# Small-table lookup moved from fp32 to bf16 matmuls, with the tables split on chip into three bf16 parts

A Trainium2 kernel in raw Bass, reviewed for correctness before it was run.

## The reference

~~~python
import numpy as np
import jax
import jax.numpy as jnp
def _softmax(x, axis=-1):
    return jax.nn.softmax(x, axis=axis)
def _gelu(x):
    return jax.nn.gelu(x, approximate=True)
def _silu(x):
    return jax.nn.silu(x)
def _sigmoid(x):
    return jax.nn.sigmoid(x)
def _layernorm(x, axis=-1, eps=1e-05):
    m = jnp.mean(x, axis=axis, keepdims=True)
    v = jnp.var(x, axis=axis, keepdims=True)
    return (x - m) / jnp.sqrt(v + eps)
def _scatter_add(tgt, idx, src, axis=0):
    return tgt.at[idx].add(src)
def _segment_sum(src, seg, n):
    return jax.ops.segment_sum(src, seg, n)
kernel_name = 'mk_dlrm_tower_d1_rec_r8_f0e18f'
def setup_inputs(seed: int=0):
    np.random.seed(seed)
    _w = jnp.asarray
    def _rec_inputs():
        import jax
        import jax.numpy as jnp
        _tk = jax.random.key(seed)
        dense_ctx = jax.random.normal(jax.random.fold_in(_tk, 190), (512, 16), jnp.float32)
        ids = jnp.stack([jax.random.randint(jax.random.fold_in(_tk, 200 + f), (512,), 0, v, jnp.int32) for f, v in enumerate([1250, 125000, 125000, 125000, 12500, 125000, 1000, 1250, 125000, 1000, 1000, 125000, 1250, 1250, 1250, 125000, 1000, 1000, 12500, 125000, 125000, 1250, 1250, 12500, 1250, 12500, 1000, 1000, 1000, 1250, 1250, 125000, 1250, 1250, 12500, 12500, 125000, 125000, 1250, 1000, 125000, 12500, 1000, 12500, 1000, 125000, 12500, 1250, 1250, 12500])], axis=1)
        tbl_0 = 0.05 * jax.random.normal(jax.random.fold_in(_tk, 500 + 0), (1250, 16), jnp.float32)
        tbl_1 = 0.05 * jax.random.normal(jax.random.fold_in(_tk, 500 + 1), (125000, 16), jnp.float32)
        tbl_2 = 0.05 * jax.random.normal(jax.random.fold_in(_tk, 500 + 2), (125000, 16), jnp.float32)
        tbl_3 = 0.05 * jax.random.normal(jax.random.fold_in(_tk, 500 + 3), (125000, 16), jnp.float32)
        tbl_4 = 0.05 * jax.random.normal(jax.random.fold_in(_tk, 500 + 4), (12500, 16), jnp.float32)
        tbl_5 = 0.05 * jax.random.normal(jax.random.fold_in(_tk, 500 + 5), (125000, 16), jnp.float32)
        tbl_6 = 0.05 * jax.random.normal(jax.random.fold_in(_tk, 500 + 6), (1000, 16), jnp.float32)
        tbl_7 = 0.05 * jax.random.normal(jax.random.fold_in(_tk, 500 + 7), (1250, 16), jnp.float32)
        tbl_8 = 0.05 * jax.random.normal(jax.random.fold_in(_tk, 500 + 8), (125000, 16), jnp.float32)
        tbl_9 = 0.05 * jax.random.normal(jax.random.fold_in(_tk, 500 + 9), (1000, 16), jnp.float32)
        tbl_10 = 0.05 * jax.random.normal(jax.random.fold_in(_tk, 500 + 10), (1000, 16), jnp.float32)
        tbl_11 = 0.05 * jax.random.normal(jax.random.fold_in(_tk, 500 + 11), (125000, 16), jnp.float32)
        tbl_12 = 0.05 * jax.random.normal(jax.random.fold_in(_tk, 500 + 12), (1250, 16), jnp.float32)
        tbl_13 = 0.05 * jax.random.normal(jax.random.fold_in(_tk, 500 + 13), (1250, 16), jnp.float32)
        tbl_14 = 0.05 * jax.random.normal(jax.random.fold_in(_tk, 500 + 14), (1250, 16), jnp.float32)
        tbl_15 = 0.05 * jax.random.normal(jax.random.fold_in(_tk, 500 + 15), (125000, 16), jnp.float32)
        tbl_16 = 0.05 * jax.random.normal(jax.random.fold_in(_tk, 500 + 16), (1000, 16), jnp.float32)
        tbl_17 = 0.05 * jax.random.normal(jax.random.fold_in(_tk, 500 + 17), (1000, 16), jnp.float32)
        tbl_18 = 0.05 * jax.random.normal(jax.random.fold_in(_tk, 500 + 18), (12500, 16), jnp.float32)
        tbl_19 = 0.05 * jax.random.normal(jax.random.fold_in(_tk, 500 + 19), (125000, 16), jnp.float32)
        tbl_20 = 0.05 * jax.random.normal(jax.random.fold_in(_tk, 500 + 20), (125000, 16), jnp.float32)
        tbl_21 = 0.05 * jax.random.normal(jax.random.fold_in(_tk, 500 + 21), (1250, 16), jnp.float32)
        tbl_22 = 0.05 * jax.random.normal(jax.random.fold_in(_tk, 500 + 22), (1250, 16), jnp.float32)
        tbl_23 = 0.05 * jax.random.normal(jax.random.fold_in(_tk, 500 + 23), (12500, 16), jnp.float32)
        tbl_24 = 0.05 * jax.random.normal(jax.random.fold_in(_tk, 500 + 24), (1250, 16), jnp.float32)
        tbl_25 = 0.05 * jax.random.normal(jax.random.fold_in(_tk, 500 + 25), (12500, 16), jnp.float32)
        tbl_26 = 0.05 * jax.random.normal(jax.random.fold_in(_tk, 500 + 26), (1000, 16), jnp.float32)
        tbl_27 = 0.05 * jax.random.normal(jax.random.fold_in(_tk, 500 + 27), (1000, 16), jnp.float32)
        tbl_28 = 0.05 * jax.random.normal(jax.random.fold_in(_tk, 500 + 28), (1000, 16), jnp.float32)
        tbl_29 = 0.05 * jax.random.normal(jax.random.fold_in(_tk, 500 + 29), (1250, 16), jnp.float32)
        tbl_30 = 0.05 * jax.random.normal(jax.random.fold_in(_tk, 500 + 30), (1250, 16), jnp.float32)
        tbl_31 = 0.05 * jax.random.normal(jax.random.fold_in(_tk, 500 + 31), (125000, 16), jnp.float32)
        tbl_32 = 0.05 * jax.random.normal(jax.random.fold_in(_tk, 500 + 32), (1250, 16), jnp.float32)
        tbl_33 = 0.05 * jax.random.normal(jax.random.fold_in(_tk, 500 + 33), (1250, 16), jnp.float32)
        tbl_34 = 0.05 * jax.random.normal(jax.random.fold_in(_tk, 500 + 34), (12500, 16), jnp.float32)
        tbl_35 = 0.05 * jax.random.normal(jax.random.fold_in(_tk, 500 + 35), (12500, 16), jnp.float32)
        tbl_36 = 0.05 * jax.random.normal(jax.random.fold_in(_tk, 500 + 36), (125000, 16), jnp.float32)
        tbl_37 = 0.05 * jax.random.normal(jax.random.fold_in(_tk, 500 + 37), (125000, 16), jnp.float32)
        tbl_38 = 0.05 * jax.random.normal(jax.random.fold_in(_tk, 500 + 38), (1250, 16), jnp.float32)
        tbl_39 = 0.05 * jax.random.normal(jax.random.fold_in(_tk, 500 + 39), (1000, 16), jnp.float32)
        tbl_40 = 0.05 * jax.random.normal(jax.random.fold_in(_tk, 500 + 40), (125000, 16), jnp.float32)
        tbl_41 = 0.05 * jax.random.normal(jax.random.fold_in(_tk, 500 + 41), (12500, 16), jnp.float32)
        tbl_42 = 0.05 * jax.random.normal(jax.random.fold_in(_tk, 500 + 42), (1000, 16), jnp.float32)
        tbl_43 = 0.05 * jax.random.normal(jax.random.fold_in(_tk, 500 + 43), (12500, 16), jnp.float32)
        tbl_44 = 0.05 * jax.random.normal(jax.random.fold_in(_tk, 500 + 44), (1000, 16), jnp.float32)
        tbl_45 = 0.05 * jax.random.normal(jax.random.fold_in(_tk, 500 + 45), (125000, 16), jnp.float32)
        tbl_46 = 0.05 * jax.random.normal(jax.random.fold_in(_tk, 500 + 46), (12500, 16), jnp.float32)
        tbl_47 = 0.05 * jax.random.normal(jax.random.fold_in(_tk, 500 + 47), (1250, 16), jnp.float32)
        tbl_48 = 0.05 * jax.random.normal(jax.random.fold_in(_tk, 500 + 48), (1250, 16), jnp.float32)
        tbl_49 = 0.05 * jax.random.normal(jax.random.fold_in(_tk, 500 + 49), (12500, 16), jnp.float32)
        _rk = jax.random.fold_in(_tk, 7)
        W_top1 = 0.0283866 * jax.random.normal(jax.random.fold_in(_tk, 801), (1241, 512), jnp.float32)
        W_top2 = 0.0441942 * jax.random.normal(jax.random.fold_in(_tk, 802), (512, 256), jnp.float32)
        W_top3 = 0.0625 * jax.random.normal(jax.random.fold_in(_tk, 803), (256, 1), jnp.float32)
        b_top1 = jnp.zeros((512,), jnp.float32)
        b_top2 = jnp.zeros((256,), jnp.float32)
        return (dense_ctx, ids, tbl_0, tbl_1, tbl_2, tbl_3, tbl_4, tbl_5, tbl_6, tbl_7, tbl_8, tbl_9, tbl_10, tbl_11, tbl_12, tbl_13, tbl_14, tbl_15, tbl_16, tbl_17, tbl_18, tbl_19, tbl_20, tbl_21, tbl_22, tbl_23, tbl_24, tbl_25, tbl_26, tbl_27, tbl_28, tbl_29, tbl_30, tbl_31, tbl_32, tbl_33, tbl_34, tbl_35, tbl_36, tbl_37, tbl_38, tbl_39, tbl_40, tbl_41, tbl_42, tbl_43, tbl_44, tbl_45, tbl_46, tbl_47, tbl_48, tbl_49, W_top1, b_top1, W_top2, b_top2, W_top3)
    dense_ctx, ids, tbl_0, tbl_1, tbl_2, tbl_3, tbl_4, tbl_5, tbl_6, tbl_7, tbl_8, tbl_9, tbl_10, tbl_11, tbl_12, tbl_13, tbl_14, tbl_15, tbl_16, tbl_17, tbl_18, tbl_19, tbl_20, tbl_21, tbl_22, tbl_23, tbl_24, tbl_25, tbl_26, tbl_27, tbl_28, tbl_29, tbl_30, tbl_31, tbl_32, tbl_33, tbl_34, tbl_35, tbl_36, tbl_37, tbl_38, tbl_39, tbl_40, tbl_41, tbl_42, tbl_43, tbl_44, tbl_45, tbl_46, tbl_47, tbl_48, tbl_49, W_top1, b_top1, W_top2, b_top2, W_top3 = _rec_inputs()
    def _L0_rec_setup():
        import jax, jax.numpy as jnp
        import numpy as np
        _NUM_FIELDS = 50
        _I_IDX, _J_IDX = np.triu_indices(_NUM_FIELDS, k=1)
        key = jax.random.key(seed)
        x = jax.random.normal(key, (2048, _NUM_FIELDS, 16), dtype=jnp.float32)
        return {'x': x}
    _L0_rec_all = _L0_rec_setup()
    _L0_rec_in = {k: v for k, v in _L0_rec_all.items() if k in ()}
    del _L0_rec_all
    return {'dense_ctx': dense_ctx, 'ids': ids, 'tbl_0': tbl_0, 'tbl_1': tbl_1, 'tbl_2': tbl_2, 'tbl_3': tbl_3, 'tbl_4': tbl_4, 'tbl_5': tbl_5, 'tbl_6': tbl_6, 'tbl_7': tbl_7, 'tbl_8': tbl_8, 'tbl_9': tbl_9, 'tbl_10': tbl_10, 'tbl_11': tbl_11, 'tbl_12': tbl_12, 'tbl_13': tbl_13, 'tbl_14': tbl_14, 'tbl_15': tbl_15, 'tbl_16': tbl_16, 'tbl_17': tbl_17, 'tbl_18': tbl_18, 'tbl_19': tbl_19, 'tbl_20': tbl_20, 'tbl_21': tbl_21, 'tbl_22': tbl_22, 'tbl_23': tbl_23, 'tbl_24': tbl_24, 'tbl_25': tbl_25, 'tbl_26': tbl_26, 'tbl_27': tbl_27, 'tbl_28': tbl_28, 'tbl_29': tbl_29, 'tbl_30': tbl_30, 'tbl_31': tbl_31, 'tbl_32': tbl_32, 'tbl_33': tbl_33, 'tbl_34': tbl_34, 'tbl_35': tbl_35, 'tbl_36': tbl_36, 'tbl_37': tbl_37, 'tbl_38': tbl_38, 'tbl_39': tbl_39, 'tbl_40': tbl_40, 'tbl_41': tbl_41, 'tbl_42': tbl_42, 'tbl_43': tbl_43, 'tbl_44': tbl_44, 'tbl_45': tbl_45, 'tbl_46': tbl_46, 'tbl_47': tbl_47, 'tbl_48': tbl_48, 'tbl_49': tbl_49, 'W_top1': W_top1, 'b_top1': b_top1, 'W_top2': W_top2, 'b_top2': b_top2, 'W_top3': W_top3}
def reference(dense_ctx, ids, tbl_0, tbl_1, tbl_2, tbl_3, tbl_4, tbl_5, tbl_6, tbl_7, tbl_8, tbl_9, tbl_10, tbl_11, tbl_12, tbl_13, tbl_14, tbl_15, tbl_16, tbl_17, tbl_18, tbl_19, tbl_20, tbl_21, tbl_22, tbl_23, tbl_24, tbl_25, tbl_26, tbl_27, tbl_28, tbl_29, tbl_30, tbl_31, tbl_32, tbl_33, tbl_34, tbl_35, tbl_36, tbl_37, tbl_38, tbl_39, tbl_40, tbl_41, tbl_42, tbl_43, tbl_44, tbl_45, tbl_46, tbl_47, tbl_48, tbl_49, W_top1, b_top1, W_top2, b_top2, W_top3):
    import jax
    import jax.numpy as jnp
    def _L0_rec_ref(x):
        import jax, jax.numpy as jnp
        import numpy as np
        _NUM_FIELDS = 50
        _I_IDX, _J_IDX = np.triu_indices(_NUM_FIELDS, k=1)
        gram = jnp.einsum('bid,bjd->bij', x, x)
        return gram[:, _I_IDX, _J_IDX]
    e = jnp.stack([tbl_0[ids[:, 0]], tbl_1[ids[:, 1]], tbl_2[ids[:, 2]], tbl_3[ids[:, 3]], tbl_4[ids[:, 4]], tbl_5[ids[:, 5]], tbl_6[ids[:, 6]], tbl_7[ids[:, 7]], tbl_8[ids[:, 8]], tbl_9[ids[:, 9]], tbl_10[ids[:, 10]], tbl_11[ids[:, 11]], tbl_12[ids[:, 12]], tbl_13[ids[:, 13]], tbl_14[ids[:, 14]], tbl_15[ids[:, 15]], tbl_16[ids[:, 16]], tbl_17[ids[:, 17]], tbl_18[ids[:, 18]], tbl_19[ids[:, 19]], tbl_20[ids[:, 20]], tbl_21[ids[:, 21]], tbl_22[ids[:, 22]], tbl_23[ids[:, 23]], tbl_24[ids[:, 24]], tbl_25[ids[:, 25]], tbl_26[ids[:, 26]], tbl_27[ids[:, 27]], tbl_28[ids[:, 28]], tbl_29[ids[:, 29]], tbl_30[ids[:, 30]], tbl_31[ids[:, 31]], tbl_32[ids[:, 32]], tbl_33[ids[:, 33]], tbl_34[ids[:, 34]], tbl_35[ids[:, 35]], tbl_36[ids[:, 36]], tbl_37[ids[:, 37]], tbl_38[ids[:, 38]], tbl_39[ids[:, 39]], tbl_40[ids[:, 40]], tbl_41[ids[:, 41]], tbl_42[ids[:, 42]], tbl_43[ids[:, 43]], tbl_44[ids[:, 44]], tbl_45[ids[:, 45]], tbl_46[ids[:, 46]], tbl_47[ids[:, 47]], tbl_48[ids[:, 48]], tbl_49[ids[:, 49]]], axis=1)
    z = _L0_rec_ref(e)
    z = z.reshape(z.shape[0], -1)
    h = jnp.concatenate([z, dense_ctx], axis=1)
    h = jnp.maximum(h @ W_top1 + b_top1, 0.0)
    h = jnp.maximum(h @ W_top2 + b_top2, 0.0)
    y = h @ W_top3
    return y
_drawn_inputs = setup_inputs
def setup_inputs(seed=0):
    import zlib
    import numpy as np
    out = dict(_drawn_inputs(seed))
    spreads = {'b_top1': (0.0, 0.1), 'b_top2': (0.0, 0.1)}
    factors = {'tbl_0': 5.47,
     'tbl_1': 4.897,
     'tbl_2': 4.37,
     'tbl_3': 4.44,
     'tbl_4': 4.58,
     'tbl_5': 4.837,
     'tbl_6': 4.315,
     'tbl_7': 4.59,
     'tbl_8': 4.895,
     'tbl_9': 4.638,
     'tbl_10': 4.604,
     'tbl_11': 4.541,
     'tbl_12': 4.307,
     'tbl_13': 4.873,
     'tbl_14': 4.717,
     'tbl_15': 4.489,
     'tbl_16': 4.89,
     'tbl_17': 4.095,
     'tbl_18': 4.721,
     'tbl_19': 5.069,
     'tbl_20': 4.494,
     'tbl_21': 4.711,
     'tbl_22': 4.774,
     'tbl_23': 5.031,
     'tbl_24': 4.527,
     'tbl_25': 4.565,
     'tbl_26': 4.634,
     'tbl_27': 5.207,
     'tbl_28': 4.58,
     'tbl_29': 4.836,
     'tbl_30': 4.932,
     'tbl_31': 5.642,
     'tbl_32': 5.038,
     'tbl_33': 4.625,
     'tbl_34': 5.383,
     'tbl_35': 4.492,
     'tbl_36': 4.617,
     'tbl_37': 4.506,
     'tbl_38': 4.659,
     'tbl_39': 4.278,
     'tbl_40': 4.789,
     'tbl_41': 5.145,
     'tbl_42': 4.726,
     'tbl_43': 4.671,
     'tbl_44': 4.854,
     'tbl_45': 4.564,
     'tbl_46': 4.642,
     'tbl_47': 4.179,
     'tbl_48': 4.746,
     'tbl_49': 4.822}
    for name, (base, spread) in spreads.items():
        noise = np.random.default_rng([zlib.crc32(name.encode()), seed]).standard_normal(out[name].shape)
        drawn = base * np.exp(spread * noise) if base else spread * noise
        out[name] = jnp.asarray(drawn.astype(out[name].dtype))
    for name, factor in factors.items():
        out[name] = (out[name] * factor).astype(out[name].dtype)
    return out
~~~

## The kernel before

This version passed the check below.

~~~python
import itertools
from contextlib import ExitStack
import numpy as np
import concourse.bass as bass
from concourse import mybir
P = 128
B = 512
TILES = B // P
F = 50
D = 16
ROWS = [1250, 125000, 125000, 125000, 12500, 125000, 1000, 1250, 125000, 1000, 1000, 125000, 1250,
        1250, 1250, 125000, 1000, 1000, 12500, 125000, 125000, 1250, 1250, 12500, 1250, 12500, 1000,
        1000, 1000, 1250, 1250, 125000, 1250, 1250, 12500, 12500, 125000, 125000, 1250, 1000, 125000,
        12500, 1000, 12500, 1000, 125000, 12500, 1250, 1250, 12500]
R = 10
SMALL = [f for f in range(F) if ROWS[f] <= R * P]
LARGE = [f for f in range(F) if ROWS[f] > R * P]
SLOTS = SMALL + LARGE
NS = len(SMALL)
NL = len(LARGE)
H1 = 512
H2 = 256
Q = 4
QP = P // Q
HALF = QP // 2
SEG = 64
WIDE = F - 1 - QP
CH = WIDE
JU = HALF // 2
UNITS = 2 * (Q // 2)
BC = 4
SC = 3
AHEAD = 3
LAG = 2
LEAD = [0, 5, 5, 6]
NBC = -(-NS // BC)
NSC = -(-NS // SC)
ROUND = 1.5 * 2 ** 23
TABLE_PARTS = [(0, 2 * SC), (2 * SC, 5 * SC), (5 * SC, NS)]
def field_groups(size):
    return [(a, min(a + size, NS)) for a in range(0, NS, size)]
def broadcasts_sent(n):
    if n == 0:
        return 0
    t, u = divmod(n - 1, NSC)
    return min(NBC * TILES, NBC * t + -(-field_groups(SC)[u][1] // BC) + AHEAD)
def selections_sent(t, u):
    return min(NSC * TILES, NSC * (t + 2) + NSC * (u + 1) // UNITS)
def build_tower(nc, ids, ids_t, ctx_t, small, w1, w2, b2, w3, ident_in, iota_in, out, *tables):
    f32 = mybir.dt.float32
    bf16 = mybir.dt.bfloat16
    i32 = mybir.dt.int32
    ALU = mybir.AluOpType
    ACT = mybir.ActivationFunctionType
    AX = mybir.AxisListType
    ctx = ExitStack()
    with ctx:
        def sb(name, shape, dt=f32):
            return ctx.enter_context(nc.sbuf_tensor(name, shape, dt))
        def ps(name, shape):
            return ctx.enter_context(nc.psum_tensor(name, shape, f32))
        def sem(name):
            return ctx.enter_context(nc.semaphore(name))
        ids_sb = sb("ids_sb", [P, TILES, F], i32)
        ids_t_sb = sb("ids_t_sb", [NS, B], i32)
        ident = sb("ident", [P, P])
        iota = sb("iota", [P, 2 + R])
        table = sb("table", [P, NS, R * D])
        w1_sb = sb("w1_sb", [P, CH, H1])
        w2_sb = sb("w2_sb", [P, H1 // P, H2])
        b2_sb = sb("b2_sb", [1, H2])
        w3_sb = sb("w3_sb", [P, H2])
        select = sb("select", [NS, NS, P], bf16)
        quot_f = sb("quot_f", [NS, B])
        quot_t = sb("quot_t", [NS, B], bf16)
        quot = sb("quot", [P, TILES, NS])
        rem = sb("rem", [P, TILES, NS])
        mask = sb("mask", [P, TILES, NS, R])
        onehot = sb("onehot", [P, 2, NS, P])
        square = sb("square", [P, BC * P])
        picked = sb("picked", [P, 3, SC, D, R])
        zeros = sb("zeros", [P, D])
        emb = sb("emb", [P, TILES, F, 2 * D])
        cols = sb("cols", [P, 2, QP, F])
        z = sb("z", [P, 2, CH, P])
        ones = sb("ones", [1, P])
        h1 = sb("h1", [P, H1])
        h1t = sb("h1t", [P, H1 // P, P])
        h2w = sb("h2w", [P, H2])
        y = sb("y", [P, TILES])
        gram = ps("gram", [P, Q, 512])
        p1 = ps("p1", [P, H1])
        pt = ps("pt", [P, H1 // P, P])
        psm = ps("psm", [P, 2, 512])
        ids_loaded = sem("ids_loaded")
        ids_t_loaded = sem("ids_t_loaded")
        consts_loaded = sem("consts_loaded")
        tables_loaded = [sem(f"tables_loaded{n}") for n in range(len(TABLE_PARTS))]
        w1_loaded = sem("w1_loaded")
        w2_loaded = sem("w2_loaded")
        ctx_loaded = [sem(f"ctx_loaded{i}") for i in range(2)]
        gathered = [sem(f"gathered{t}") for t in range(TILES)]
        select_ready = sem("select_ready")
        quot_ready = sem("quot_ready")
        z_cleared = sem("z_cleared")
        bcast_made = sem("bcast_made")
        bcast_used = sem("bcast_used")
        onehot_ready = sem("onehot_ready")
        rows_made = sem("rows_made")
        rows_used = sem("rows_used")
        folded = sem("folded")
        zeros_ready = sem("zeros_ready")
        padded = sem("padded")
        z_padded = sem("z_padded")
        cols_ready = sem("cols_ready")
        gram_made = sem("gram_made")
        z_low = sem("z_low")
        z_high = sem("z_high")
        z_used = sem("z_used")
        h1_ready = sem("h1_ready")
        h1t_made = sem("h1t_made")
        h1t_ready = sem("h1t_ready")
        p2_made = sem("p2_made")
        p2_used = sem("p2_used")
        y_ready = sem("y_ready")
        stored = sem("stored")
        act_step = sem("act_step")
        dve_step = sem("dve_step")
        block = ctx.enter_context(nc.Block())
        sums = [p1[:], psm[:, 1, :]]
        pt_flat = pt[:].rearrange("p k b -> p (k b)")
        def copy_unit(copy, t, u, h):
            r, qp = divmod(u, Q // 2)
            base = SEG * h
            zt = z[:, t % 2, :, :].rearrange("p c (q j) -> p q j c", q=Q)
            j0 = HALF * h + JU * r
            q = slice(2 * qp, 2 * qp + 2)
            g = gram[:, q, 0:JU * (F - 1)].rearrange("p q (j y) -> p q j y", j=JU)
            copy(zt[0:F, q, j0:j0 + JU, 0:WIDE], g[base:base + F, :, :, QP:QP + WIDE])
            copy(zt[SEG:SEG + QP, q, j0:j0 + JU, 0:QP // 2], g[base:base + QP, :, :, 0:QP:2])
            return copy(zt[SEG + QP:P, q, j0:j0 + JU, 0:QP // 2], g[base:base + QP, :, :, 1:QP:2])
        @block.sync
        def _(sp):
            sp.dma_start(ids_sb[:], ids).then_inc(ids_loaded, 16)
            sp.dma_start(ids_t_sb[:], ids_t).then_inc(ids_t_loaded, 16)
            sp.dma_start(iota[:], iota_in).then_inc(consts_loaded, 16)
            sp.dma_start(ident[:], ident_in).then_inc(consts_loaded, 16)
            for n, (a, b) in enumerate(TABLE_PARTS):
                sp.dma_start(table[:, a:b, :], small.rearrange("p (s c) -> p s c", s=NS)[:, a:b, :]
                             ).then_inc(tables_loaded[n], 16)
            sp.dma_start(w1_sb[:], w1.rearrange("p (c n) -> p c n", c=CH)).then_inc(w1_loaded, 16)
            sp.dma_start(w2_sb[:], w2.rearrange("(k p) n -> p k n", p=P)).then_inc(w2_loaded, 16)
            sp.dma_start(b2_sb[:], b2).then_inc(w2_loaded, 16)
            sp.dma_start(w3_sb[:], w3.to_broadcast([P, H2])).then_inc(w2_loaded, 16)
            sp.wait_ge(z_cleared, 1)
            for t in range(TILES):
                if t >= 2:
                    sp.wait_ge(z_used, t - 1)
                sp.dma_start(z[SEG:SEG + D, t % 2, CH - 1, :], ctx_t[:, t, :]).then_inc(ctx_loaded[t % 2], 16)
            sp.wait_ge(y_ready, TILES)
            sp.dma_start(out.rearrange("(p t) o -> p (t o)", t=TILES), y[:]).then_inc(stored, 16)
            sp.wait_ge(stored, 16)
        @block.gpsimd
        def _(pool):
            pool.wait_ge(ids_loaded, 16)
            for t in range(TILES):
                for s in range(NS, F):
                    nc.gpsimd.indirect_dma_start(
                        emb[:, t, s, 0:D], None, tables[s - NS],
                        bass.IndirectOffsetOnAxis(ap=ids_sb[:, t, s:s + 1], axis=0),
                    ).then_inc(gathered[t], 16)
        @block.scalar
        def _(act):
            act.wait_ge(consts_loaded, 32)
            nc.scalar.activation(select[:], ident[0:NS, 0:NS].unsqueeze(2).to_broadcast([NS, NS, P]),
                                 ACT.Copy).then_inc(select_ready, 1)
            def onehots(t):
                groups = field_groups(BC)
                for u, (a, b) in enumerate(groups):
                    n = NBC * t + u
                    act.wait_ge(bcast_made, n + 1)
                    if n >= 1:
                        act.wait_ge(onehot_ready, n)
                    nc.scalar.activation(square[:, 0:(b - a) * P], pt_flat[:, 0:(b - a) * P], ACT.Square,
                                         bias=iota[:, 1 + R:2 + R]).then_inc(bcast_used, 1)
                    if t >= 2 and u == 0:
                        act.wait_ge(rows_made, NSC * (t - 1))
                    act.wait_ge(bcast_used, n + 1)
                    nc.scalar.activation(onehot[:, t % 2, a:b, :],
                                         square[:, 0:(b - a) * P].rearrange("p (f b) -> p f b", b=P),
                                         ACT.Relu, bias=1.0, scale=-1.0).then_inc(onehot_ready, 1)
                    yield
            def pad(t):
                nc.scalar.copy(emb[:, t, :, D:], zeros[:].unsqueeze(1).to_broadcast([P, F, D])).then_inc(padded, 1)
            def clear(n):
                zb, c0 = n % 2, CH // 2 * (n // 2)
                c1 = CH if n // 2 else CH // 2
                nc.scalar.copy(z[QP:SEG, zb, c0:c1, :], zeros[QP:SEG].unsqueeze(1).to_broadcast([QP, (c1 - c0) * P // D, D])
                               ).then_inc(z_padded, 1)
            def hidden(t):
                act.wait_ge(z_used, t + 1)
                if t >= 1:
                    act.wait_ge(h1t_made, t)
                nc.scalar.activation(h1[:], sums[t % 2], ACT.Relu).then_inc(h1_ready, 1)
                act.wait_ge(h1t_made, t + 1)
                if t >= 1:
                    act.wait_ge(p2_made, t)
                nc.scalar.copy(h1t[:], pt[:]).then_inc(h1t_ready, 1)
            units = itertools.chain.from_iterable(onehots(t) for t in range(TILES))
            act.wait_ge(zeros_ready, 1)
            for n in range(broadcasts_sent(2 * NSC)):
                next(units)
                if n >= NBC - 1 and n % 2 == 0 and (n - NBC + 1) // 2 < TILES:
                    pad((n - NBC + 1) // 2)
                elif n >= NBC and n % 2:
                    clear((n - NBC) // 2)
            for t in range(TILES):
                if t >= 2:
                    hidden(t - 2)
                act.wait_ge(z_padded, 4)
                for u in range(UNITS):
                    before = selections_sent(t, u - 1) if u else selections_sent(t - 1, UNITS - 1)
                    for _ in range(broadcasts_sent(selections_sent(t, u)) - broadcasts_sent(before)):
                        next(units)
                    act.wait_ge(gram_made, UNITS * t + u + 1)
                    copy_unit(nc.scalar.copy, t, u, 0).then_inc(z_low, 1)
            hidden(TILES - 2)
            hidden(TILES - 1)
        @block.vector
        def _(dve):
            steps = [0]
            def step(ins):
                steps[0] += 1
                ins.then_inc(dve_step, 1)
                dve.wait_ge(dve_step, steps[0])
            nc.vector.memset(zeros[:], 0.0).then_inc(zeros_ready, 1)
            nc.vector.memset(ones[:], 1.0)
            step(nc.vector.memset(z[SEG:P, :, CH - 1, :], 0.0))
            nc.vector.memset(z[SEG + QP:SEG + QP + 1, :, CH - 1, :], 1.0).then_inc(z_cleared, 1)
            dve.wait_ge(ids_t_loaded, 16)
            step(nc.vector.tensor_scalar(quot_f[:], ids_t_sb[:], -(R - 1) / 2, 1.0 / R, ALU.add, ALU.mult))
            nc.vector.tensor_scalar(quot_t[:], quot_f[:], ROUND, -ROUND, ALU.add, ALU.add).then_inc(quot_ready, 1)
            dve.wait_ge(ids_loaded, 16)
            step(nc.vector.tensor_scalar(quot[:], ids_sb[:, :, 0:NS], -(R - 1) / 2, 1.0 / R, ALU.add, ALU.mult))
            step(nc.vector.tensor_scalar(quot[:], quot[:], ROUND, -ROUND, ALU.add, ALU.add))
            step(nc.vector.scalar_tensor_tensor(rem[:], quot[:], -float(R), ids_sb[:, :, 0:NS],
                                                ALU.mult, ALU.add))
            dve.wait_ge(consts_loaded, 32)
            for t in range(TILES):
                ins = nc.vector.tensor_tensor(mask[:, t], rem[:, t].unsqueeze(2).to_broadcast([P, NS, R]),
                                              iota[:, 1:1 + R].unsqueeze(1).to_broadcast([P, NS, R]),
                                              ALU.is_equal)
            step(ins)
            def fold(t, u):
                m = NSC * t + u
                a, b = field_groups(SC)[u]
                dve.wait_ge(rows_used, m + 1)
                nc.vector.tensor_reduce(emb[:, t, a:b, 0:D], picked[:, m % 3, 0:b - a], AX.X,
                                        ALU.add).then_inc(folded, 1)
            def small_tables(t):
                groups = field_groups(SC)
                for u in range(NSC):
                    m = NSC * t + u
                    a, b = groups[u]
                    k = b - a
                    dve.wait_ge(rows_made, m + 1)
                    if m >= 3:
                        dve.wait_ge(folded, m - 2)
                    nc.vector.tensor_tensor(picked[:, m % 3, 0:k],
                                            psm[:, m % 2, 0:k * R * D].rearrange("p (f r d) -> p f d r", r=R, d=D),
                                            mask[:, t, a:b, :].unsqueeze(2).to_broadcast([P, k, D, R]),
                                            ALU.mult).then_inc(rows_used, 1)
                    if u >= 1:
                        fold(t, u - 1)
                    yield
                fold(t, NSC - 1)
            def columns(t, a, b):
                return nc.vector.transpose(cols[:, t % 2, :, a:b].rearrange("p j s -> p s j"), emb[:, t, a:b, :])
            def last_layer(t):
                if t == 0:
                    dve.wait_ge(w2_loaded, 48)
                dve.wait_ge(p2_made, t + 1)
                nc.vector.scalar_tensor_tensor(h2w[:], psm[:, 0, 0:H2], 0.0, w3_sb[:], ALU.max, ALU.mult,
                                               accum_out=y[:, t:t + 1]).then_inc(y_ready, 1)
            def all_columns(t):
                dve.wait_ge(folded, NSC * (t + 1))
                dve.wait_ge(padded, t + 1)
                columns(t, 0, NS)
                dve.wait_ge(gathered[t], 16 * NL)
                columns(t, NS, F).then_inc(cols_ready, 1)
            for _ in small_tables(0):
                pass
            for u, _ in enumerate(small_tables(1)):
                if u == NSC - 4:
                    all_columns(0)
            for t in range(TILES):
                small = small_tables(t + 2) if t + 2 < TILES else iter(())
                if t >= 2:
                    dve.wait_ge(gram_made, UNITS * (t - 1))
                if t >= 1:
                    all_columns(t)
                if t >= 2:
                    last_layer(t - 2)
                dve.wait_ge(z_padded, 4)
                for u in range(UNITS):
                    for _ in range(NSC * (u + 1) // UNITS - NSC * u // UNITS):
                        next(small, None)
                    dve.wait_ge(gram_made, UNITS * t + u + 1)
                    copy_unit(nc.vector.tensor_copy, t, u, 1).then_inc(z_high, 1)
                for _ in small:
                    pass
            last_layer(TILES - 2)
            last_layer(TILES - 1)
        @block.tensor
        def _(pe):
            def broadcast_steps():
                for n in range(NBC * TILES):
                    t = n // NBC
                    a, b = field_groups(BC)[n % NBC]
                    if n >= 1:
                        pe.wait_ge(bcast_used, n)
                    for f in range(a, b):
                        ins = nc.tensor.matmul(pt[:, f - a, :], select[:, f, :], quot_t[:, P * t:P * (t + 1)],
                                               start=True, stop=True)
                    ins.then_inc(bcast_made, 1)
                    yield
            broadcasts = broadcast_steps()
            def small_steps(t):
                for u, (a, b) in enumerate(field_groups(SC)):
                    m = NSC * t + u
                    for _ in range(broadcasts_sent(m + 1) - broadcasts_sent(m)):
                        next(broadcasts)
                    if m >= 2:
                        pe.wait_ge(rows_used, m - 1)
                    pe.wait_ge(onehot_ready, NBC * t + -(-b // BC))
                    for n, part in enumerate(TABLE_PARTS):
                        if t == 0 and a == part[0]:
                            pe.wait_ge(tables_loaded[n], 16)
                    for f in range(a, b):
                        k = ROWS[SLOTS[f]] // R
                        ins = nc.tensor.matmul(psm[:, m % 2, (f - a) * R * D:(f - a + 1) * R * D],
                                               onehot[0:k, t % 2, f, :], table[0:k, f, :],
                                               start=True, stop=True)
                    ins.then_inc(rows_made, 1)
                    yield
            def first_layer(t):
                pe.wait_ge(z_low, UNITS * (t + 1))
                pe.wait_ge(z_high, UNITS * (t + 1))
                pe.wait_ge(ctx_loaded[t % 2], 16 * (t // 2 + 1))
                if t == 0:
                    pe.wait_ge(w1_loaded, 16)
                elif t == 1:
                    pe.wait_ge(rows_used, NSC * TILES)
                else:
                    pe.wait_ge(h1_ready, t - 1)
                for c in range(CH):
                    ins = nc.tensor.matmul(sums[t % 2], z[:, t % 2, c, :], w1_sb[:, c, :],
                                           start=(c == 0), stop=(c == CH - 1))
                    if c == CH - 1:
                        ins.then_inc(z_used, 1)
                    yield
            def transpose_hidden(t):
                pe.wait_ge(h1_ready, t + 1)
                if t >= 1:
                    pe.wait_ge(h1t_ready, t)
                else:
                    pe.wait_ge(bcast_used, NBC * TILES)
                for k in range(H1 // P):
                    ins = nc.tensor.transpose(pt[:, k, :], h1[:, P * k:P * (k + 1)], ident[:])
                ins.then_inc(h1t_made, 1)
            def second_layer(t):
                if t == 0:
                    pe.wait_ge(w2_loaded, 48)
                    pe.wait_ge(rows_used, NSC * TILES)
                else:
                    pe.wait_ge(y_ready, t)
                nc.tensor.matmul(psm[:, 0, 0:H2], ones[:], b2_sb[:], start=True, stop=False)
                pe.wait_ge(h1t_ready, t + 1)
                for k in range(H1 // P):
                    ins = nc.tensor.matmul(psm[:, 0, 0:H2], h1t[:, k, :], w2_sb[:, k, :],
                                           start=False, stop=(k == H1 // P - 1))
                ins.then_inc(p2_made, 1)
            def gram_products(t):
                pe.wait_ge(cols_ready, t + 1)
                for u in range(UNITS):
                    r, qp = divmod(u, Q // 2)
                    if UNITS * t + u >= 2:
                        pe.wait_ge(z_low, UNITS * t + u - 1)
                        pe.wait_ge(z_high, UNITS * t + u - 1)
                    for jj in range(JU):
                        j = JU * r + jj
                        for h in range(2):
                            for q in (2 * qp, 2 * qp + 1):
                                side = (h + q) % 2
                                e = cols[QP * q:QP * q + D, t % 2, HALF * side + j, :]
                                ins = nc.tensor.matmul(
                                    gram[SEG * side:SEG * side + F, q, jj * (F - 1):(jj + 1) * (F - 1)],
                                    e, e[:, 1:F], start=True, stop=True)
                            if jj == JU - 1 and h == 1:
                                ins.then_inc(gram_made, 1)
                            yield
            GROUPS = UNITS * JU * 2
            def share(steps, n, g):
                for _ in range(n * (g + 1) // GROUPS - n * g // GROUPS):
                    next(steps, None)
            pe.wait_ge(select_ready, 1)
            pe.wait_ge(quot_ready, 1)
            pe.wait_ge(consts_loaded, 32)
            pe.wait_ge(z_cleared, 1)
            for t in range(2):
                for _ in small_steps(t):
                    pass
            layers = [first_layer(t) for t in range(TILES)]
            for t in range(TILES):
                small = small_steps(t + 2) if t + 2 < TILES else iter(())
                layer = layers[t - 1] if t >= 1 else iter(())
                for _ in range(LEAD[t]):
                    next(layer)
                for g, _ in enumerate(gram_products(t)):
                    if t >= 2 and g == 1:
                        transpose_hidden(t - 2)
                    if t >= 2 and g == 9:
                        second_layer(t - 2)
                    share(small, NSC, g)
                    share(layer, CH - LEAD[t] - LAG, g)
                for _ in layer:
                    pass
            last = layers[TILES - 1]
            next(last)
            next(last)
            transpose_hidden(TILES - 2)
            next(last)
            next(last)
            second_layer(TILES - 2)
            for _ in last:
                pass
            transpose_hidden(TILES - 1)
            second_layer(TILES - 1)
def pair_index(i, j):
    return i * (2 * F - i - 1) // 2 + j - i - 1
def weight_rows():
    pairs = F * (F - 1) // 2
    bias, zero = pairs + D, pairs + D + 1
    rows = np.full((P, CH), zero)
    for yy in range(1, F):
        c, p0 = (yy - QP - 1, 0) if yy > QP else ((yy - 1) // 2, SEG + QP * ((yy - 1) % 2))
        for i in range(yy):
            a, b = sorted((SLOTS[i], SLOTS[yy]))
            rows[p0 + i, c] = pair_index(a, b)
    rows[SEG:SEG + D, CH - 1] = pairs + np.arange(D)
    rows[SEG + QP, CH - 1] = bias
    return rows
def kernel(**inputs):
    import concourse.bacc as bacc
    from concourse.bass_utils import run_bass_kernel_spmd
    a = {k: np.asarray(v) for k, v in inputs.items()}
    w1 = np.concatenate([a["W_top1"], a["b_top1"][None], np.zeros((1, H1), np.float32)])
    ids = a["ids"][:, SLOTS]
    packed = [np.concatenate([a[f"tbl_{f}"].reshape(-1, R * D),
                              np.zeros((P - ROWS[f] // R, R * D), np.float32)]) for f in SMALL]
    arrays = {
        "ids": ids.reshape(P, TILES * F),
        "ids_t": ids[:, :NS].reshape(P, TILES, NS).transpose(2, 1, 0).reshape(NS, B),
        "ctx_t": a["dense_ctx"].reshape(P, TILES, D).transpose(2, 1, 0),
        "small": np.stack(packed, 1).reshape(P, NS * R * D),
        "w1": w1[weight_rows()].reshape(P, CH * H1),
        "w2": a["W_top2"],
        "b2": a["b_top2"][None],
        "w3": a["W_top3"].reshape(1, H2),
        "ident": np.eye(P, dtype=np.float32),
        "iota": np.concatenate([np.arange(P)[:, None], np.tile(np.arange(R), (P, 1)), -np.arange(P)[:, None]], 1).astype(np.float32),
    }
    arrays = {f"in_{name}": np.ascontiguousarray(x) for name, x in arrays.items()}
    nc = bacc.Bacc("TRN2", target_bir_lowering=False, num_devices=1)
    args = []
    for name, x in arrays.items():
        args.append(nc.dram_tensor(name, x.shape, mybir.dt.from_np(x.dtype), kind="ExternalInput").ap())
    out = nc.dram_tensor("y_out", (B, 1), mybir.dt.float32, kind="ExternalOutput").ap()
    tabs = []
    for f in LARGE:
        arrays[f"tbl_{f}"] = x = np.ascontiguousarray(a[f"tbl_{f}"])
        tabs.append(nc.dram_tensor(f"tbl_{f}", x.shape, mybir.dt.from_np(x.dtype), kind="ExternalInput").ap())
    args[0] = args[0].rearrange("p (t f) -> p t f", t=TILES)
    build_tower(nc, *args, out, *tabs)
    return run_bass_kernel_spmd(nc, [arrays], core_ids=[0]).results[0]["y_out"]
~~~

## The change

The one-hot matmuls that fetch rows of the 26 small embedding tables should run on bf16 operands instead of fp32. Each fp32 table is split on chip into a high, a middle and a low bf16 part. ScalarE rounds, VectorE subtracts in place, and three accumulating matmuls per field add the parts back to the fp32 value in PSUM. The table load is cut into four pieces: two are split before the lookups start, and two are split between the first lookup groups.

~~~diff
--- before.py
+++ after.py
@@ -35,9 +35,10 @@
 LEAD = [0, 5, 5, 6]
 NBC = -(-NS // BC)
 NSC = -(-NS // SC)
 ROUND = 1.5 * 2 ** 23
-TABLE_PARTS = [(0, 2 * SC), (2 * SC, 5 * SC), (5 * SC, NS)]
+TABLE_PARTS = [(0, SC), (SC, 3 * SC), (3 * SC, 6 * SC), (6 * SC, NS)]
+EARLY = 2
 def field_groups(size):
     return [(a, min(a + size, NS)) for a in range(0, NS, size)]
 def broadcasts_sent(n):
     if n == 0:
@@ -65,8 +66,9 @@
         ids_t_sb = sb("ids_t_sb", [NS, B], i32)
         ident = sb("ident", [P, P])
         iota = sb("iota", [P, 2 + R])
         table = sb("table", [P, NS, R * D])
+        table_bf = sb("table_bf", [P, 3, NS, R * D], bf16)
         w1_sb = sb("w1_sb", [P, CH, H1])
         w2_sb = sb("w2_sb", [P, H1 // P, H2])
         b2_sb = sb("b2_sb", [1, H2])
         w3_sb = sb("w3_sb", [P, H2])
@@ -75,9 +77,9 @@
         quot_t = sb("quot_t", [NS, B], bf16)
         quot = sb("quot", [P, TILES, NS])
         rem = sb("rem", [P, TILES, NS])
         mask = sb("mask", [P, TILES, NS, R])
-        onehot = sb("onehot", [P, 2, NS, P])
+        onehot = sb("onehot", [P, 2, NS, P], bf16)
         square = sb("square", [P, BC * P])
         picked = sb("picked", [P, 3, SC, D, R])
         zeros = sb("zeros", [P, D])
         emb = sb("emb", [P, TILES, F, 2 * D])
@@ -95,8 +97,12 @@
         ids_loaded = sem("ids_loaded")
         ids_t_loaded = sem("ids_t_loaded")
         consts_loaded = sem("consts_loaded")
         tables_loaded = [sem(f"tables_loaded{n}") for n in range(len(TABLE_PARTS))]
+        high_ready = sem("high_ready")
+        rest_ready = sem("rest_ready")
+        middle_ready = sem("middle_ready")
+        low_ready = sem("low_ready")
         w1_loaded = sem("w1_loaded")
         w2_loaded = sem("w2_loaded")
         ctx_loaded = [sem(f"ctx_loaded{i}") for i in range(2)]
         gathered = [sem(f"gathered{t}") for t in range(TILES)]
@@ -189,8 +195,14 @@
                     nc.scalar.activation(onehot[:, t % 2, a:b, :],
                                          square[:, 0:(b - a) * P].rearrange("p (f b) -> p f b", b=P),
                                          ACT.Relu, bias=1.0, scale=-1.0).then_inc(onehot_ready, 1)
                     yield
+            def split(n):
+                a, b = TABLE_PARTS[n]
+                act.wait_ge(tables_loaded[n], 16)
+                nc.scalar.copy(table_bf[:, 0, a:b, :], table[:, a:b, :]).then_inc(high_ready, 1)
+                act.wait_ge(rest_ready, n + 1)
+                nc.scalar.copy(table_bf[:, 1, a:b, :], table[:, a:b, :]).then_inc(middle_ready, 1)
             def pad(t):
                 nc.scalar.copy(emb[:, t, :, D:], zeros[:].unsqueeze(1).to_broadcast([P, F, D])).then_inc(padded, 1)
             def clear(n):
                 zb, c0 = n % 2, CH // 2 * (n // 2)
@@ -207,10 +219,14 @@
                     act.wait_ge(p2_made, t)
                 nc.scalar.copy(h1t[:], pt[:]).then_inc(h1t_ready, 1)
             units = itertools.chain.from_iterable(onehots(t) for t in range(TILES))
             act.wait_ge(zeros_ready, 1)
+            for n in range(EARLY):
+                split(n)
             for n in range(broadcasts_sent(2 * NSC)):
                 next(units)
+                if n >= AHEAD and EARLY + n - AHEAD < len(TABLE_PARTS):
+                    split(EARLY + n - AHEAD)
                 if n >= NBC - 1 and n % 2 == 0 and (n - NBC + 1) // 2 < TILES:
                     pad((n - NBC + 1) // 2)
                 elif n >= NBC and n % 2:
                     clear((n - NBC) // 2)
@@ -236,8 +252,16 @@
             nc.vector.memset(zeros[:], 0.0).then_inc(zeros_ready, 1)
             nc.vector.memset(ones[:], 1.0)
             step(nc.vector.memset(z[SEG:P, :, CH - 1, :], 0.0))
             nc.vector.memset(z[SEG + QP:SEG + QP + 1, :, CH - 1, :], 1.0).then_inc(z_cleared, 1)
+            def split(n):
+                a, b = TABLE_PARTS[n]
+                dve.wait_ge(high_ready, n + 1)
+                nc.vector.tensor_tensor(table[:, a:b, :], table[:, a:b, :], table_bf[:, 0, a:b, :],
+                                        ALU.subtract).then_inc(rest_ready, 1)
+                dve.wait_ge(middle_ready, n + 1)
+                nc.vector.tensor_tensor(table_bf[:, 2, a:b, :], table[:, a:b, :], table_bf[:, 1, a:b, :],
+                                        ALU.subtract).then_inc(low_ready, 1)
             dve.wait_ge(ids_t_loaded, 16)
             step(nc.vector.tensor_scalar(quot_f[:], ids_t_sb[:], -(R - 1) / 2, 1.0 / R, ALU.add, ALU.mult))
             nc.vector.tensor_scalar(quot_t[:], quot_f[:], ROUND, -ROUND, ALU.add, ALU.add).then_inc(quot_ready, 1)
             dve.wait_ge(ids_loaded, 16)
@@ -245,8 +269,10 @@
             step(nc.vector.tensor_scalar(quot[:], quot[:], ROUND, -ROUND, ALU.add, ALU.add))
             step(nc.vector.scalar_tensor_tensor(rem[:], quot[:], -float(R), ids_sb[:, :, 0:NS],
                                                 ALU.mult, ALU.add))
             dve.wait_ge(consts_loaded, 32)
+            for n in range(EARLY):
+                split(n)
             for t in range(TILES):
                 ins = nc.vector.tensor_tensor(mask[:, t], rem[:, t].unsqueeze(2).to_broadcast([P, NS, R]),
                                               iota[:, 1:1 + R].unsqueeze(1).to_broadcast([P, NS, R]),
                                               ALU.is_equal)
@@ -287,10 +313,11 @@
                 dve.wait_ge(padded, t + 1)
                 columns(t, 0, NS)
                 dve.wait_ge(gathered[t], 16 * NL)
                 columns(t, NS, F).then_inc(cols_ready, 1)
-            for _ in small_tables(0):
-                pass
+            for u, _ in enumerate(small_tables(0)):
+                if EARLY + u < len(TABLE_PARTS):
+                    split(EARLY + u)
             for u, _ in enumerate(small_tables(1)):
                 if u == NSC - 4:
                     all_columns(0)
             for t in range(TILES):
@@ -332,16 +359,17 @@
                         next(broadcasts)
                     if m >= 2:
                         pe.wait_ge(rows_used, m - 1)
                     pe.wait_ge(onehot_ready, NBC * t + -(-b // BC))
-                    for n, part in enumerate(TABLE_PARTS):
-                        if t == 0 and a == part[0]:
-                            pe.wait_ge(tables_loaded[n], 16)
+                    for n, piece in enumerate(TABLE_PARTS):
+                        if t == 0 and a == piece[0]:
+                            pe.wait_ge(low_ready, n + 1)
                     for f in range(a, b):
                         k = ROWS[SLOTS[f]] // R
-                        ins = nc.tensor.matmul(psm[:, m % 2, (f - a) * R * D:(f - a + 1) * R * D],
-                                               onehot[0:k, t % 2, f, :], table[0:k, f, :],
-                                               start=True, stop=True)
+                        for part in range(3):
+                            ins = nc.tensor.matmul(psm[:, m % 2, (f - a) * R * D:(f - a + 1) * R * D],
+                                                   onehot[0:k, t % 2, f, :], table_bf[0:k, part, f, :],
+                                                   start=(part == 0), stop=(part == 2))
                     ins.then_inc(rows_made, 1)
                     yield
             def first_layer(t):
                 pe.wait_ge(z_low, UNITS * (t + 1))
~~~

## The check

The check is the build for the chip, then a run in the instruction-level simulator with its race detector on. The run must end, and the outputs must be finite and agree with the reference within bounds. The ways it can end:

A. it passes
B. a data race: two accesses to the same memory (SBUF, PSUM or DRAM) that nothing orders, a PSUM bank conflict among them
C. a semaphore race: a wait that different increments can meet, or an increment or clear that is not ordered with a wait and can change what the wait sees
D. deadlock or hang: instructions wait on each other for ever, whether the build finds the cycle, the simulator stops, or the run times out
E. NaN or inf turns up in an output or on the way
F. wrong values: finite, but they differ from the reference by more than the check allows
G. a read of memory that was never written or still holds another tile's data, or an access out of bounds
H. the build refuses the kernel: no space, an operand or instruction that the hardware rules do not allow, or a check of the builder such as low-precision accumulation
I. the chip stops the program with an error

## The review, before the run

Constants: NS = 26, NL = 24, NBC = 7, NSC = 9. `TABLE_PARTS` is (0,3), (3,9), (9,18), (18,26), which covers all 26 fields without overlap.

**Order inside a split.** Four accesses to `table` piece n matter.
- ACT waits `tables_loaded[n]`, reads `table`, writes `table_bf[:, 0]` and raises `high_ready`.
- DVE waits `high_ready, n + 1` before its in-place subtract, so the overwrite follows both the DMA and ACT's read.
- ACT waits `rest_ready, n + 1` before reading the remainder.
- DVE waits `middle_ready, n + 1` before the second subtract. Its read of `table` after its own write is ordered through ACT: `rest_ready`, then `middle_ready`.

PE waits only `low_ready, n + 1`. The ACT writes of parts 0 and 1 lie before that increment through DVE's two waits. PE no longer reads `table`, so the in-place change affects nobody else.

**Semaphore counts.** Each new semaphore has one incrementing engine and reaches 4. ACT runs `split` for 0 and 1, then at n = 3 and n = 4 (`EARLY + n - AHEAD` = 2, 3). DVE runs 0 and 1, then after u = 0 and u = 1 of `small_tables(0)` (2, 3). PE groups begin at 0, 3, 6, ..., 24, so `a == piece[0]` matches 0, 3, 9 and 18 and every wait is emitted. For t >= 1 the earlier PE waits still cover the reads.

**Deadlock.** This is the place that deserves the least trust, because ACT now blocks on DVE in the middle of the one-hot stream.
- Splits 0 and 1 need only loads, `zeros_ready` and DVE's startup arithmetic. None of these needs PE.
- `broadcasts_sent(1)` = 1 + 3 = 4, so PE emits four broadcasts before its first lookup, needing `bcast_used` 3. ACT finishes units 0 to 3, then enters split 2.
- DVE enters split 2 after `rows_made` 1. That needs `onehot_ready` 1 and `low_ready` 1, both available without split 2.
- ACT unit 4 needs `bcast_made` 5. PE sends that in u = 1 because `broadcasts_sent(2)` = 5, and it needs `bcast_used` 4, which comes before split 2 on ACT.
- DVE reaches split 3 after `rows_made` 2, which needs `onehot_ready` 2 and `low_ready` 2, both earlier. ACT reaches it after unit 4.
- PE first needs `low_ready` 3 at u = 3 and `low_ready` 4 at u = 6, after both splits.

No cycle is found.

**PSUM.** Three fields use 480 of the 512 fp32 columns of one bank. The `part` loop is innermost, so each field's group closes before the next `start=(part == 0)`. The Trainium skill's page "PSUM — Partial Sum Buffer" says a new start clears a bank's written bits but keeps the data. The finished fields therefore keep their sums, as they did when every matmul was a start. `share` advances `small_steps` by whole steps, so nothing else enters that bank mid-group. `rows_made` sits on the last matmul, and `pe.wait_ge(rows_used, m - 1)` still guards bank reuse.

**One-hot buffer.** The dtype is now bf16. The values are 0 or 1, hence exact. Reuse of `onehot[:, t % 2]` is still held by `act.wait_ge(rows_made, NSC * (t - 1))`.

**Numerics.** Rounding to bf16 leaves a remainder of at most 2^-9 relative. The next rounding leaves about 2^-18, and that fits the third part because fp32 ends near 2^-23. Both subtractions are exact and the partial sums fit fp32, so the lookup returns the original value.

**Operands and space.** Both matmul operands are bf16 and start at partition 0, with k = 125 or 100 rows, and the output is fp32. The subtracts mix fp32 and bf16 inputs in SBUF on the same partitions. The kernel already mixes int32 and fp32 on DVE. SBUF adds 24,960 bytes for `table_bf` and saves 13,312 on `onehot`. The total is about 183,300 bytes per partition, under the roughly 208 KiB the skill's page "SBUF — State Buffer" gives. PSUM stays at eight banks.

**Uninitialised reads.** The four DMAs fill all of `table`. Every `table_bf` piece is written before its PE wait can pass.

Chances: A 93%, B 2%, C 0.5%, D 1.5%, E 0.3%, F 1%, G 0.4%, H 1%, I 0.3%.
Forecast: A

## The result

The version passed the check.

## An earlier try

An earlier version of this change deadlocked:

~~~text
DeadlockException: Deadlock detected!
simulate(): machine quiescent with 31 timeline(s) still parked — deadlock:
  core 0 I-2160: parked on SemWait { wait: SyncWait { sync_type: semaphore, id: 96, ant_name: Some("barrier_Pool_Activation_PE_DVE_SP_gather"), wait_mode: sem_ge_imm, wait_value: Some(4), wait_reg: None }, receive_overhead_ns: 8 }
  core 0 I-385: parked on SemWait { wait: SyncWait { sync_type: semaphore, id: 108, ant_name: Some("rest_ready"), wait_mode: sem_ge_imm, wait_value: Some(3), wait_reg: None }, receive_overhead_ns: 8 }
  core 0 I-387: parked on DeviceAcquire { device: Engine { engine: Activation, component: WAIT_STAGE }, role: OTHER, parts: DeviceParts { mask: 65535, mode: 0 } }
  core 0 I-659: parked on SemWait { wait: SyncWait { sync_type: semaphore, id: 125, ant_name: Some("rows_made"), wait_mode: sem_ge_imm, wait_value: Some(1), wait_reg: None }, receive_overhead_ns: 7 }
  core 0 I-661: parked on DeviceAcquire { device: Engine { engine: DVE, component: WAIT_STAGE }, role: OTHER, parts: DeviceParts { mask: 65535, mode: 0 } }
[cut]
~~~

From that version to this one:

~~~diff
--- before.py
+++ after.py
@@ -224,8 +224,8 @@
                 split(n)
             for n in range(broadcasts_sent(2 * NSC)):
                 next(units)
-                if EARLY + n < len(TABLE_PARTS):
-                    split(EARLY + n)
+                if n >= AHEAD and EARLY + n - AHEAD < len(TABLE_PARTS):
+                    split(EARLY + n - AHEAD)
                 if n >= NBC - 1 and n % 2 == 0 and (n - NBC + 1) // 2 < TILES:
                     pad((n - NBC + 1) // 2)
                 elif n >= NBC and n % 2:
~~~

## Which parts matter

Each of these was run through the same check:

- the change without its part at lines 291 to 343 (from `for _ in small_tables(0):`) of the kernel before: was refused by the build ("AssertionError: matmul: lhsT has dtype dt.bfloat16 and rhs dt.float32; when either input is float32 or float32r both must have the same dtype (the compiler back end fails NEFF generation with NCC_IBIR034 "Mixing of 32-bit and non-32-bit Matmult inputs not supported"); tensor_copy one operand into a tile of the other's dtype /   line 510, in kernel: build_tower(nc, *args, out, *tabs) /   line 340, in build_tower: @block.tensor")

## Why

**Where ACT blocks on DVE.** This is the riskiest place, and the earlier try settles it. There the condition was `if EARLY + n < len(TABLE_PARTS)`, so ACT ran `split(2)` straight after one-hot unit 0. The three engines' code order was then:

- ACT: unit 0, then `split(2)` with `act.wait_ge(rest_ready, n + 1)`, which is 3, then unit 1. Unit 1's Square is what raises `bcast_used` to 2.
- DVE: splits 0 and 1, the masks, then `dve.wait_ge(rows_made, m + 1)`, which is 1. Only after that comes its own `split(2)`, which raises `rest_ready` to 3.
- PE: `broadcasts_sent(1)` = 1 + `AHEAD` = 4 broadcasts, then the first lookup, which raises `rows_made`. Broadcast index 2 first waits for `bcast_used` 2.

So ACT waits for DVE, DVE for PE, and PE for an ACT unit that stands behind ACT's own wait. The log shows two of the three sides: one instruction parked on `rest_ready` at 3 and one on `rows_made` at 1. No PE line is among those printed, so its side comes from counting the code.

The passing version delays the split with `if n >= AHEAD and EARLY + n - AHEAD < len(TABLE_PARTS)`. ACT now finishes units 0 to 3 before `split(2)`. PE's fourth broadcast needs `bcast_used` 3, which unit 2 gives. The first lookup then needs `onehot_ready` 1 and `low_ready` 1, both earlier, so DVE reaches its `split(2)`. By the same count, starting one unit earlier would still hold and starting two units earlier would close the cycle again (not run).

`split(3)` follows unit 4. That unit needs `bcast_made` 5, which PE sends in its second group once `bcast_used` is 4. DVE's `split(3)` needs `rows_made` 2, which asks for that fifth broadcast, `onehot_ready` 2 and `low_ready` 2, none of which needs `split(3)`. PE's waits for `low_ready` 3 and 4 come at fields 9 and 18, `u` = 3 and `u` = 6.

**The in-place subtract.** DVE overwrites `table[:, a:b, :]` between two reads of it by ACT. `dve.wait_ge(high_ready, n + 1)` puts the overwrite after ACT's first read. `act.wait_ge(rest_ready, n + 1)` puts ACT's second read after the overwrite. `dve.wait_ge(middle_ready, n + 1)` closes the chain, so PE's single wait on `low_ready` covers all three parts. Dropping `high_ready` would let the subtract race the copy (not run).

**Operand types.** `onehot` became bf16, so the table operand had to change with it. With the part from `for _ in small_tables(0):` to the lookup matmul left out, the build refused the mix: "lhsT has dtype dt.bfloat16 and rhs dt.float32". That run stops at the build, so it says nothing about the omitted late DVE splits.

**Accumulation.** `part` is the innermost loop, with `start=(part == 0)`. Each field's three matmuls therefore close before the next start in the same bank. With `part` outside `f`, a later field's start would clear the written bits of an open sum, and the next part would overwrite it (not run).

**Numerics.** Three 8-bit significands cover fp32's 24 bits, so the parts add back exactly within normal range. The pass agrees with this but shows only agreement within the check's bounds, not bit equality. It shows nothing about whether the kernel became faster.

## On a chip

The pass leaves open how the chip rounds ScalarE's fp32-to-bf16 copies and whether its three-part sums match the simulator bit for bit; nothing shown settles that. That a start keeps the finished fields' data in the bank rests on the Trainium skill's page "PSUM — Partial Sum Buffer", which reports it as measured on trn2. No run on a chip is shown.

## The review in hindsight

The forecast was right, and the review put its least trust where the earlier try had in fact failed. The deciding step was the count "PE emits four broadcasts before its first lookup, needing `bcast_used` 3. ACT finishes units 0 to 3, then enters split 2." That compares PE's demand with the place of ACT's blocking wait, which is the comparison the earlier try fails: unit 0 gives `bcast_used` 1 and PE needs 3. The review carried the count through `split(3)` and both later `low_ready` waits.

Two figures are off. The review says rounding to bf16 "leaves a remainder of at most 2^-9 relative" and the next "about 2^-18". With an 8-bit significand, rounding to nearest leaves up to about 2^-8, then about 2^-17. The conclusion stands. Counted in units of the fp32 last place, the first remainder is at most 2^15. Rounding that to 8 bits leaves at most 2^6, which fits the third part.

The review did not say how much room the placement has. By count it could start one unit earlier and no more.

## What to carry to other kernels

When a blocking hand-off is inserted into one engine's stream, count how far the other engines must run to answer it, and check that nothing they need stands behind the new wait. A producer that runs ahead (four broadcasts before the first lookup here) limits how early the hand-off may come. When one matmul operand moves to bf16, move the other in the same change, since the build refuses a mix with fp32. When a matmul becomes an accumulating group, close each group before the next start in the same bank and quadrant, because a start clears the written bits of the whole bank there.
